# Weight-preparation block: butterfly subtractions shared between Vector and Pool, attention weight scaling moved to Scalar, output-bias matmul and small reductions reordered

A Trainium2 kernel in raw Bass, reviewed for correctness before it was run.

## The reference

~~~python
import numpy as np
import jax
import jax.numpy as jnp
def _softmax(x, axis=-1):
    return jax.nn.softmax(x, axis=axis)
def _gelu(x):
    return jax.nn.gelu(x, approximate=True)
def _silu(x):
    return jax.nn.silu(x)
def _sigmoid(x):
    return jax.nn.sigmoid(x)
def _layernorm(x, axis=-1, eps=1e-05):
    m = jnp.mean(x, axis=axis, keepdims=True)
    v = jnp.var(x, axis=axis, keepdims=True)
    return (x - m) / jnp.sqrt(v + eps)
def _scatter_add(tgt, idx, src, axis=0):
    return tgt.at[idx].add(src)
def _segment_sum(src, seg, n):
    return jax.ops.segment_sum(src, seg, n)
kernel_name = 'mk_sandwich_d1_jaxref_r4_36db59'
def setup_inputs(seed: int=0):
    np.random.seed(seed)
    _w = jnp.asarray
    def _L0_attn_setup():
        import jax, jax.numpy as jnp
        import numpy as np
        D_IN = 512
        D_OUT = 512
        N_HEADS = 16
        D_KV_COMP = 128
        D_ROPE = 32
        D_HEAD = D_OUT // N_HEADS
        SPLIT = D_HEAD - D_ROPE
        B, S = (2, 512)
        def _rotary_cos_sin(seq_len):
            inv_freq = 1.0 / 10000.0 ** (jnp.arange(0, D_ROPE, 2, dtype=jnp.float32) / D_ROPE)
            freqs = jnp.arange(seq_len, dtype=jnp.float32)[:, None] * inv_freq[None, :]
            emb = jnp.concatenate([freqs, freqs], axis=-1)
            cos = jnp.cos(emb)[None, :, None, :]
            sin = jnp.sin(emb)[None, :, None, :]
            return (cos, sin)
        def _apply_rotary(t, cos, sin):
            t1, t2 = jnp.split(t, 2, axis=-1)
            rot = jnp.concatenate([-t2, t1], axis=-1)
            return t * cos + rot * sin
        def _reference_tuple_inner(x, W_dkv, b_dkv, W_dq, b_dq, W_uk, b_uk, W_uv, b_uv, W_uq, b_uq, W_qr, b_qr, W_kr, b_kr, W_o, b_o):
            B_, S_, _ = x.shape
            c_kv = x @ W_dkv + b_dkv
            k = (c_kv @ W_uk + b_uk).reshape(B_, S_, N_HEADS, SPLIT)
            v = (c_kv @ W_uv + b_uv).reshape(B_, S_, N_HEADS, D_HEAD)
            c_q = x @ W_dq + b_dq
            q_base = (c_q @ W_uq + b_uq).reshape(B_, S_, N_HEADS, SPLIT)
            q_rot = (c_q @ W_qr + b_qr).reshape(B_, S_, N_HEADS, D_ROPE)
            cos, sin = _rotary_cos_sin(S_)
            q_rot = _apply_rotary(q_rot, cos, sin)
            k_rot = _apply_rotary((x @ W_kr + b_kr).reshape(B_, S_, N_HEADS, D_ROPE), cos, sin)
            q = jnp.concatenate([q_base, q_rot], axis=-1)
            k = jnp.concatenate([k, k_rot], axis=-1)
            scores = jnp.einsum('bqhd,bkhd->bhqk', q, k) / jnp.sqrt(jnp.float32(D_HEAD))
            attn = jax.nn.softmax(scores, axis=-1)
            out = jnp.einsum('bhqk,bkhd->bqhd', attn, v)
            out = out.reshape(B_, S_, N_HEADS * D_HEAD) @ W_o + b_o
            return (out, c_kv, k_rot)
        key = jax.random.key(seed)
        ks = jax.random.split(key, 16)
        sd = lambda fan_in: 1.0 / np.sqrt(fan_in)
        def lin(k, fan_in, fan_out):
            kw, kb = jax.random.split(k)
            W = jax.random.uniform(kw, (fan_in, fan_out), jnp.float32, -sd(fan_in), sd(fan_in))
            b = jax.random.uniform(kb, (fan_out,), jnp.float32, -sd(fan_in), sd(fan_in))
            return (W, b)
        W_dkv, b_dkv = lin(ks[0], D_OUT, D_KV_COMP)
        W_dq, b_dq = lin(ks[1], D_OUT, D_KV_COMP)
        W_uk, b_uk = lin(ks[2], D_KV_COMP, N_HEADS * SPLIT)
        W_uv, b_uv = lin(ks[3], D_KV_COMP, N_HEADS * D_HEAD)
        W_uq, b_uq = lin(ks[4], D_KV_COMP, N_HEADS * SPLIT)
        W_qr, b_qr = lin(ks[5], D_KV_COMP, N_HEADS * D_ROPE)
        W_kr, b_kr = lin(ks[6], D_IN, N_HEADS * D_ROPE)
        W_o, b_o = lin(ks[7], N_HEADS * D_HEAD, D_OUT)
        x = jax.random.normal(ks[8], (B, S, D_IN), jnp.float32)
        return dict(x=x, W_dkv=W_dkv, b_dkv=b_dkv, W_dq=W_dq, b_dq=b_dq, W_uk=W_uk, b_uk=b_uk, W_uv=W_uv, b_uv=b_uv, W_uq=W_uq, b_uq=b_uq, W_qr=W_qr, b_qr=b_qr, W_kr=W_kr, b_kr=b_kr, W_o=W_o, b_o=b_o)
    _L0_attn_in = _L0_attn_setup()
    def _L0_ffn_setup():
        import jax, jax.numpy as jnp
        import numpy as np
        HIDDEN = 512
        INTER = 2048
        SCALE = 64.0
        def fwht(x):
            orig_shape = x.shape
            n = orig_shape[-1]
            x = x.reshape(-1, n)
            h = 1
            while h < n:
                x = x.reshape(-1, n // (2 * h), 2, h)
                a, b = (x[:, :, 0, :], x[:, :, 1, :])
                x = jnp.stack([a + b, a - b], axis=2).reshape(-1, n)
                h *= 2
            return (x / jnp.sqrt(jnp.asarray(n, x.dtype))).reshape(orig_shape)
        key = jax.random.key(seed)
        ks = jax.random.split(key, 8)
        inp = jax.random.normal(ks[0], (4, 512, HIDDEN), dtype=jnp.float32)
        SU_ug = jnp.where(jax.random.bernoulli(ks[1], 0.5, (HIDDEN,)), 1.0, -1.0).astype(jnp.float32)
        SU_dp = jnp.where(jax.random.bernoulli(ks[2], 0.5, (INTER,)), 1.0, -1.0).astype(jnp.float32)
        Wscale_ug = jax.random.uniform(ks[3], (2 * INTER,), jnp.float32, 0.5, 1.5)
        Wscale_dp = jax.random.uniform(ks[4], (HIDDEN,), jnp.float32, 0.5, 1.5)
        W_up = jax.random.normal(ks[5], (INTER, HIDDEN), dtype=jnp.float32) * 0.02
        W_gate = jax.random.normal(ks[6], (INTER, HIDDEN), dtype=jnp.float32) * 0.02
        W_down = jax.random.normal(ks[7], (HIDDEN, INTER), dtype=jnp.float32) * 0.02
        return {'input': inp, 'SU_ug': SU_ug, 'SU_dp': SU_dp, 'Wscale_ug': Wscale_ug, 'Wscale_dp': Wscale_dp, 'W_up': W_up, 'W_gate': W_gate, 'W_down': W_down}
    _L0_ffn_in = _L0_ffn_setup()
    _d = {'L0_attn_x': _L0_attn_in['x'], 'L0_attn_W_dkv': _L0_attn_in['W_dkv'], 'L0_attn_b_dkv': _L0_attn_in['b_dkv'], 'L0_attn_W_dq': _L0_attn_in['W_dq'], 'L0_attn_b_dq': _L0_attn_in['b_dq'], 'L0_attn_W_uk': _L0_attn_in['W_uk'], 'L0_attn_b_uk': _L0_attn_in['b_uk'], 'L0_attn_W_uv': _L0_attn_in['W_uv'], 'L0_attn_b_uv': _L0_attn_in['b_uv'], 'L0_attn_W_uq': _L0_attn_in['W_uq'], 'L0_attn_b_uq': _L0_attn_in['b_uq'], 'L0_attn_W_qr': _L0_attn_in['W_qr'], 'L0_attn_b_qr': _L0_attn_in['b_qr'], 'L0_attn_W_kr': _L0_attn_in['W_kr'], 'L0_attn_b_kr': _L0_attn_in['b_kr'], 'L0_attn_W_o': _L0_attn_in['W_o'], 'L0_attn_b_o': _L0_attn_in['b_o'], 'L0_ffn_SU_ug': _L0_ffn_in['SU_ug'], 'L0_ffn_SU_dp': _L0_ffn_in['SU_dp'], 'L0_ffn_Wscale_ug': _L0_ffn_in['Wscale_ug'], 'L0_ffn_Wscale_dp': _L0_ffn_in['Wscale_dp'], 'L0_ffn_W_up': _L0_ffn_in['W_up'], 'L0_ffn_W_gate': _L0_ffn_in['W_gate'], 'L0_ffn_W_down': _L0_ffn_in['W_down']}
    _x0 = _d['L0_attn_x']
    _d['L0_attn_x'] = jax.random.normal(jax.random.fold_in(jax.random.key(seed), 1), (8, 512, 512), dtype=_x0.dtype)
    del _x0
    return _d
def reference(L0_attn_x, L0_attn_W_dkv, L0_attn_b_dkv, L0_attn_W_dq, L0_attn_b_dq, L0_attn_W_uk, L0_attn_b_uk, L0_attn_W_uv, L0_attn_b_uv, L0_attn_W_uq, L0_attn_b_uq, L0_attn_W_qr, L0_attn_b_qr, L0_attn_W_kr, L0_attn_b_kr, L0_attn_W_o, L0_attn_b_o, L0_ffn_SU_ug, L0_ffn_SU_dp, L0_ffn_Wscale_ug, L0_ffn_Wscale_dp, L0_ffn_W_up, L0_ffn_W_gate, L0_ffn_W_down):
    def _L0_attn_ref(x, W_dkv, b_dkv, W_dq, b_dq, W_uk, b_uk, W_uv, b_uv, W_uq, b_uq, W_qr, b_qr, W_kr, b_kr, W_o, b_o):
        import jax, jax.numpy as jnp
        import numpy as np
        D_IN = 512
        D_OUT = 512
        N_HEADS = 16
        D_KV_COMP = 128
        D_ROPE = 32
        D_HEAD = D_OUT // N_HEADS
        SPLIT = D_HEAD - D_ROPE
        B, S = (2, 512)
        def _rotary_cos_sin(seq_len):
            inv_freq = 1.0 / 10000.0 ** (jnp.arange(0, D_ROPE, 2, dtype=jnp.float32) / D_ROPE)
            freqs = jnp.arange(seq_len, dtype=jnp.float32)[:, None] * inv_freq[None, :]
            emb = jnp.concatenate([freqs, freqs], axis=-1)
            cos = jnp.cos(emb)[None, :, None, :]
            sin = jnp.sin(emb)[None, :, None, :]
            return (cos, sin)
        def _apply_rotary(t, cos, sin):
            t1, t2 = jnp.split(t, 2, axis=-1)
            rot = jnp.concatenate([-t2, t1], axis=-1)
            return t * cos + rot * sin
        def _reference_tuple_inner(x, W_dkv, b_dkv, W_dq, b_dq, W_uk, b_uk, W_uv, b_uv, W_uq, b_uq, W_qr, b_qr, W_kr, b_kr, W_o, b_o):
            B_, S_, _ = x.shape
            c_kv = x @ W_dkv + b_dkv
            k = (c_kv @ W_uk + b_uk).reshape(B_, S_, N_HEADS, SPLIT)
            v = (c_kv @ W_uv + b_uv).reshape(B_, S_, N_HEADS, D_HEAD)
            c_q = x @ W_dq + b_dq
            q_base = (c_q @ W_uq + b_uq).reshape(B_, S_, N_HEADS, SPLIT)
            q_rot = (c_q @ W_qr + b_qr).reshape(B_, S_, N_HEADS, D_ROPE)
            cos, sin = _rotary_cos_sin(S_)
            q_rot = _apply_rotary(q_rot, cos, sin)
            k_rot = _apply_rotary((x @ W_kr + b_kr).reshape(B_, S_, N_HEADS, D_ROPE), cos, sin)
            q = jnp.concatenate([q_base, q_rot], axis=-1)
            k = jnp.concatenate([k, k_rot], axis=-1)
            scores = jnp.einsum('bqhd,bkhd->bhqk', q, k) / jnp.sqrt(jnp.float32(D_HEAD))
            attn = jax.nn.softmax(scores, axis=-1)
            out = jnp.einsum('bhqk,bkhd->bqhd', attn, v)
            out = out.reshape(B_, S_, N_HEADS * D_HEAD) @ W_o + b_o
            return (out, c_kv, k_rot)
        return _reference_tuple_inner(x, W_dkv, b_dkv, W_dq, b_dq, W_uk, b_uk, W_uv, b_uv, W_uq, b_uq, W_qr, b_qr, W_kr, b_kr, W_o, b_o)[0]
    def _L0_ffn_ref(input, SU_ug, SU_dp, Wscale_ug, Wscale_dp, W_up, W_gate, W_down):
        import jax, jax.numpy as jnp
        import numpy as np
        HIDDEN = 512
        INTER = 2048
        SCALE = 64.0
        def fwht(x):
            orig_shape = x.shape
            n = orig_shape[-1]
            x = x.reshape(-1, n)
            h = 1
            while h < n:
                x = x.reshape(-1, n // (2 * h), 2, h)
                a, b = (x[:, :, 0, :], x[:, :, 1, :])
                x = jnp.stack([a + b, a - b], axis=2).reshape(-1, n)
                h *= 2
            return (x / jnp.sqrt(jnp.asarray(n, x.dtype))).reshape(orig_shape)
        n = SU_ug.shape[0]
        x = input.reshape(-1, n)
        x = fwht(x * SU_ug) / SCALE
        x_up = x @ W_up.T * (Wscale_ug[:INTER] * SCALE)
        x_gate = x @ W_gate.T * (Wscale_ug[INTER:] * SCALE)
        x = jax.nn.silu(x_gate) * x_up
        x = fwht(x * SU_dp) / SCALE
        x = x @ W_down.T * (Wscale_dp * SCALE)
        return x.reshape(input.shape)
    x = L0_attn_x
    x = x + _layernorm(_L0_attn_ref(_layernorm(x, axis=-1), L0_attn_W_dkv, L0_attn_b_dkv, L0_attn_W_dq, L0_attn_b_dq, L0_attn_W_uk, L0_attn_b_uk, L0_attn_W_uv, L0_attn_b_uv, L0_attn_W_uq, L0_attn_b_uq, L0_attn_W_qr, L0_attn_b_qr, L0_attn_W_kr, L0_attn_b_kr, L0_attn_W_o, L0_attn_b_o), axis=-1)
    x = x + _layernorm(_L0_ffn_ref(_layernorm(x, axis=-1), L0_ffn_SU_ug, L0_ffn_SU_dp, L0_ffn_Wscale_ug, L0_ffn_Wscale_dp, L0_ffn_W_up, L0_ffn_W_gate, L0_ffn_W_down), axis=-1)
    return x
_drawn_inputs = setup_inputs
def setup_inputs(seed=0):
    import zlib
    import numpy as np
    out = dict(_drawn_inputs(seed))
    spreads = {}
    factors = {'L0_attn_b_dq': 32.013, 'L0_attn_b_qr': 8.0, 'L0_attn_b_kr': 28.73}
    for name, (base, spread) in spreads.items():
        noise = np.random.default_rng([zlib.crc32(name.encode()), seed]).standard_normal(out[name].shape)
        drawn = base * np.exp(spread * noise) if base else spread * noise
        out[name] = jnp.asarray(drawn.astype(out[name].dtype))
    for name, factor in factors.items():
        out[name] = (out[name] * factor).astype(out[name].dtype)
    return out
~~~

## The kernel before

This version passed the check below.

Parts that the change does not touch are left out, as marked.

~~~python
from contextlib import ExitStack
import numpy as np
import concourse.bass as bass
from concourse import mybir
F32 = mybir.dt.float32
F16 = mybir.dt.float16
U32 = mybir.dt.uint32
ALU = mybir.AluOpType
ACT = mybir.ActivationFunctionType
AX = mybir.AxisListType
RMAX = bass.bass_isa.ReduceOp.max
P = 128
NB, S, D = 8, 512, 512
T = S // P
KT = D // P
NH, DH = 16, 32
HG = P // DH
NG = NH // HG
INTER = 2048
NJ = INTER // P
HALF = 256
STACK = 3 * DH
EPS = 1e-5
PASSES = ((0, 0), (0, 1), (1, 0))
W_TOP = 16.0
D_TOP = 256.0
Q_SHIFT, K_SHIFT = 2.0 ** -17, 2.0 ** -4
V_SHIFT = 2.0 ** -12
MAX_SHIFT = 2.0 ** 15
H_SHIFT = 2.0 ** -14
ROW_SHIFT = 2.0 ** 12
A_KR, A_O, A_DQ, A_DKV, A_QR, A_UV, A_N = 0, 4, 8, 9, 10, 11, 12
# ... lines 33 to 42 left out
FILL = (
# ... lines 44 to 90 left out
PLAN = att_steps()
ATT = [s for s in PLAN if isinstance(s, tuple)]
FFN = ffn_steps()
AHEAD = sum(s for s in PLAN[PLAN.index("NEXT"):] if isinstance(s, int))
BOTH = weave(PLAN, FFN, AHEAD)
HEAD = [(d, s) for d, s in BOTH if d == 0]
REST = [(0, s) for s in FFN[AHEAD:]]
ITEMS = [s for s in ATT if s[0] in ("ln1", "c", "v", "proj", "stack", "smax", "maxrow", "st", "o", "ln2")]
ITEM = {s: n for n, s in enumerate(ITEMS)}
IPB = len(ITEMS) // 2
assert len(ITEMS) % 2 == 0
SCRATCH = [s for s in ATT if s[0] in ("xn", "proj", "norm", "on")]
SCR = {s: n for n, s in enumerate(SCRATCH)}
NS = len(SCRATCH)
NST = NG * 2 * T * 2
NAV = NG * 2 * T
def setup_block(nc, a, ps, ps16, sem, sb, w):
    with ExitStack() as stage:
# ... lines 109 to 140 left out
        s_up, s_gate, s_down = sem("s_up"), sem("s_gate"), sem("s_down")
        s_own = sem("s_own")
        s_pool = sem("s_pool")
        s_upmax = sem("s_upmax")
        s_max, s_maxall = sem("s_max"), sem("s_maxall")
        s_bo, s_scales = sem("s_bo"), sem("s_scales")
        s_scaled, s_hi, s_lo = sem("s_scaled"), sem("s_hi"), sem("s_lo")
        s_add, s_sub = sem("s_add"), sem("s_sub")
        s_tp, s_tc, s_hp = sem("s_tp"), sem("s_tc"), sem("s_hp")
        s_whi, s_wlo = sem("s_whi"), sem("s_wlo")
        s_factors = sem("s_factors")
        s_dscaled = sem("s_dscaled")
        attr = w["att_raw"]
        down = w["down_raw"].rearrange("p a n -> p (a n)")
        down_t = nat[0]
        CH = 4
        chunks = [(m, c) for m in range(3) for c in range(CH)]
        def natural(m, c):
            if m == 2:
                return down[:, c * INTER:(c + 1) * INTER]
            return nat[m][:, 4 * c:4 * c + 4, :].rearrange("p i n -> p (i n)")
        def stages(m):
            return [(1, 2), (2, 1)] if m < 2 else [(1, 8), (2, 4), (4, 2), (8, 1)]
        def halves(t, m, h):
            n = 2048 // (2 * h * P)
            r = t.rearrange("p (n r q) -> p n r q", n=n, r=2)
            return r[:, :, 0, :], r[:, :, 1, :]
        block = stage.enter_context(nc.Block())
        @block.sync
        def _(sp):
            sp.dma_start(attr[:, A_KR:A_KR + KT, :], a["W_kr"].rearrange("(k p) n -> p k n", p=P)).then_inc(s_attw, 16)
            sp.dma_start(attr[:, A_O:A_O + KT, :], a["W_o"].rearrange("(k p) n -> p k n", p=P)).then_inc(s_attw, 16)
            sp.dma_start(attr[:, A_DQ, :].rearrange("p (k n) -> p k n", k=KT),
                         a["W_dq"].rearrange("(k p) n -> p k n", p=P)).then_inc(s_attw, 16)
            sp.dma_start(attr[:, A_DKV, :].rearrange("p (k n) -> p k n", k=KT),
                         a["W_dkv"].rearrange("(k p) n -> p k n", p=P)).then_inc(s_attw, 16)
            sp.dma_start(attr[:, A_QR, :], a["W_qr"]).then_inc(s_attw, 16)
            sp.dma_start(attr[:, A_UV, :], a["W_uv"]).then_inc(s_attw, 16)
            for m, (name, s) in enumerate((("W_up", s_up), ("W_gate", s_gate))):
                src = a[name].rearrange("(i p) n -> p i n", p=P)
                for c in range(CH):
                    sp.dma_start(nat[m][:, 4 * c:4 * c + 4, :], src[:, 4 * c:4 * c + 4, :]).then_inc(s, 16)
            src = a["W_down"].rearrange("(o p) n -> p o n", p=P)
            for c in range(CH):
                sp.dma_start(natural(2, c), src[:, c, :]).then_inc(s_down, 16)
        @block.gpsimd
        def _(pool):
            nc.gpsimd.memset(ident32[:], 0.0).then_inc(s_pool, 1)
            nc.gpsimd.memset(w["ident"][:], 0.0).then_inc(s_pool, 1)
            pool.wait_ge(s_pool, 2)
            for t in (ident32, w["ident"]):
                nc.gpsimd.affine_select(out=t[:], in_=t[:], compare_op=ALU.not_equal, fill=1.0, base=0,
                                        pattern=[[-1, P]], channel_multiplier=1).then_inc(s_pool, 1)
            k = 0
            def differences(m):
                nonlocal k
                for c in range(CH):
                    if m < 2:
                        pool.wait_ge((s_up, s_gate)[m], 16 * CH)
                    if k == 0:
                        pool.wait_ge(s_upmax, 1)
                    for i, (h, _) in enumerate(stages(m)):
                        src, dst = (natural(m, c), fly[:]) if i % 2 == 0 else (fly[:], natural(m, c))
                        if k:
                            pool.wait_ge(s_add, k)
                            pool.wait_ge(s_sub, k)
                        x0, x1 = halves(src, m, h)
                        nc.gpsimd.tensor_tensor(halves(dst, m, h)[1], x0, x1, ALU.subtract).then_inc(s_sub, 1)
                        k += 1
            differences(0)
            pool.wait_ge(s_max, 1)
            nc.gpsimd.partition_all_reduce(m_all[:, 0:C_N], m_own[:, 0:C_N], P, RMAX).then_inc(s_maxall, 1)
            differences(1)
            pool.wait_ge(s_add, k)
            pool.wait_ge(s_scales, 1)
            for n in range(A_N):
                col = C_KR if n < A_O else C_O if n < A_DQ else {A_DQ: C_DQ, A_DKV: C_DKV, A_QR: C_QR, A_UV: C_UV}[n]
                if n == 0:
                    pool.wait_ge(s_sub, k)
                nc.gpsimd.tensor_scalar(split32[:, n % 2, :], attr[:, n, :], scale[:, col:col + 1], None,
                                        ALU.mult).then_inc(s_scaled, 1)
                pool.wait_ge(s_scaled, n + 1)
                pool.wait_ge(s_hi, n + 1)
                nc.gpsimd.tensor_tensor(w["att_w"][:, n, 1, :], split32[:, n % 2, :], w["att_w"][:, n, 0, :],
                                        ALU.subtract).then_inc(s_lo, 1)
            pool.wait_ge(s_lo, A_N)
            differences(2)
        @block.scalar
        def _(sc):
            for dst, name in ((b512[:, 0, :], "b_kr"), (b512[:, 1, :], "b_qr"), (bo, "b_o")):
                sc.dma_start(dst, a[name].partition_broadcast(P)).then_inc(s_bias, 16)
            small = [(b_uv_col[:], a["b_uv"].rearrange("(k p) -> p k", p=P)),
                     (c_raw[:, 0:1], a["b_dq"].rearrange("(p o) -> p o", o=1)),
                     (c_raw[:, 1:2], a["b_dkv"].rearrange("(p o) -> p o", o=1)),
                     (su_ug[:], a["SU_ug"].rearrange("(k p) -> p k", p=P)),
                     (su_dp[:], a["SU_dp"].rearrange("(k p) -> p k", p=P)),
                     (ws_up[:], a["Wscale_ug"][0:INTER].rearrange("(k p) -> p k", p=P)),
                     (ws_gate[:], a["Wscale_ug"][INTER:2 * INTER].rearrange("(k p) -> p k", p=P)),
                     (ws_dp[:], a["Wscale_dp"].rearrange("(k p) -> p k", p=P)),
                     (w["rope"][:], a["rope"].rearrange("i (t p) d -> p i t d", p=P)),
                     (had[:], a["had"])]
            for dst, src in small:
                sc.dma_start(dst, src, allow_slow_non_contiguous=True).then_inc(s_small, 16)
            sc.wait_ge(s_down, 16 * CH)
            sc.wait_ge(s_small, 16 * 10)
            for c in range(CH):
                nc.scalar.activation(natural(2, c), natural(2, c), ACT.Copy, scale=ws_dp[:, c:c + 1]).then_inc(s_dscaled, 1)
            hp = 0
            tc = 0
            def rotated(n_tiles, fac, dst):
                nonlocal hp
                for i in range(n_tiles):
                    sc.wait_ge(s_hp, hp + 1)
                    nc.scalar.activation(dst(i)[0], ps[:, 4 + hp % 4, :], ACT.Copy, scale=fac(i)).then_inc(s_whi, 1)
                    hp += 1
            sc.wait_ge(s_factors, 1)
            for n, (m, c) in enumerate(chunks):
                if n == 4:
                    sc.wait_ge(s_scales, 1)
                for q in range(4):
                    sc.wait_ge(s_tp, tc + 1)
                    if m < 2:
                        if tc >= 4:
                            sc.wait_ge(s_hp, tc - 3)
                        dst = hadT[:, q * 512:(q + 1) * 512]
                    else:
                        dst = down_t[:, 4 * q:4 * q + 4, c * P:(c + 1) * P]
                    src = ps[:, tc % 4, :] if m < 2 else ps[:, tc % 4, :].rearrange("p (i n) -> p i n", i=4)
                    nc.scalar.activation(dst, src, ACT.Copy).then_inc(s_tc, 1)
                    tc += 1
                    if 3 <= n < 6:
                        i = (n - 3) * 4 + q
                        sc.wait_ge(s_scaled, i + 1)
                        nc.scalar.activation(w["att_w"][:, i, 0, :], split32[:, i % 2, :], ACT.Copy).then_inc(s_hi, 1)
                if m < 2:
                    wt, f = ((w["up_w"], up_f), (w["gate_w"], gate_f))[m]
                    rotated(4, lambda i: f[:, i:i + 1], lambda i: (wt[:, i, 0, c * 512:(c + 1) * 512],))
            rotated(NJ, lambda i: down_f[:, i:i + 1], lambda i: (w["down_w"][:, i, 0, :],))
        @block.tensor
        def _(pe):
            pe.wait_ge(s_attw, 16 * 6)
            pe.wait_ge(s_bo, 1)
            for k in range(KT):
                mm = nc.tensor.matmul(ps[:, 7, :], b_uv_rep[:, k, :], attr[:, A_O + k, :], start=k == 0, stop=k == KT - 1)
            mm.then_inc(s_bo, 1)
            pe.wait_ge(s_pool, 4)
            pe.wait_ge(s_small, 16 * 10)
            tr = hp = 0
            done = 0
            for m, c in chunks:
                done += len(stages(m))
                pe.wait_ge(s_add, done)
                pe.wait_ge(s_sub, done)
                for q in range(4):
                    if tr >= 4:
                        pe.wait_ge(s_tc, tr - 3)
                    for i in range(4):
                        blk = (i * 4 + q) if m < 2 else (q * 4 + i)
                        mm = nc.tensor.transpose(ps[:, tr % 4, i * P:(i + 1) * P], natural(m, c)[:, blk * P:(blk + 1) * P],
                                                 ident32[:])
                    mm.then_inc(s_tp, 1)
                    tr += 1
                if m < 2:
                    for q in range(4):
                        pe.wait_ge(s_tc, tr - 3 + q)
                        if hp == 3:
                            pe.wait_ge(s_scales, 1)
                        if hp >= 4:
                            pe.wait_ge(s_wlo, hp - 3)
                        nc.tensor.matmul(ps[:, 4 + hp % 4, :], had[:], hadT[:, q * 512:(q + 1) * 512],
                                         start=True, stop=True).then_inc(s_hp, 1)
                        hp += 1
            for i in range(NJ):
                pe.wait_ge(s_tc, 48)
                pe.wait_ge(s_wlo, hp - 3)
                nc.tensor.matmul(ps[:, 4 + hp % 4, :], had[:], down_t[:, i, :],
                                 start=True, stop=True).then_inc(s_hp, 1)
                hp += 1
        @block.vector
        def _(dve):
            chain = [0]
            def link(ins):
                chain[0] += 1
                ins.then_inc(s_own, 1)
                dve.wait_ge(s_own, chain[0])
            ts, tt_, stt = nc.vector.tensor_scalar, nc.vector.tensor_tensor, nc.vector.scalar_tensor_tensor
            def biggest(out_, in_, ax=AX.X):
                link(nc.vector.tensor_reduce(out_, in_, ax, ALU.max, apply_absolute_value=True))
            link(nc.vector.memset(w["ones"][:], 1.0))
            for pick, rows, value in ((w["pick_q"], (0, 64), ROW_SHIFT), (w["pick_k"], (32, 96), 1.0)):
                link(nc.vector.memset(pick[:], 0.0))
                for r in rows:
                    link(nc.vector.memset(pick[r:r + 1, :], value))
            link(nc.vector.memset(m_own[:], 0.0))
            link(nc.vector.memset(one[:], 1.0))
            dve.wait_ge(s_small, 16 * 10)
            dve.wait_ge(s_bias, 16 * 3)
            for k in range(KT):
                link(ts(b_uv_rep[:, k, :], had[:], 0.0, b_uv_col[:, k:k + 1], ALU.mult, ALU.add))
            nc.vector.memset(one[:], 1.0).then_inc(s_bo, 1)
            link(tt_(prod[:], ws_up[:], ws_gate[:], ALU.mult))
            link(tt_(prod[:], prod[:], su_dp[:], ALU.mult))
            dve.wait_ge(s_attw, 16 * 6)
            for col, lo, n in ((C_KR, A_KR, KT), (C_O, A_O, KT), (C_DQ, A_DQ, 1), (C_DKV, A_DKV, 1), (C_QR, A_QR, 1),
                               (C_UV, A_UV, 1)):
                biggest(m_own[:, col:col + 1], attr[:, lo:lo + n, :].rearrange("p k n -> p (k n)"))
            biggest(m_own[:, C_SU:C_SU + 1], su_ug[:])
            biggest(m_own[:, C_PROD:C_PROD + 1], prod[:])
            biggest(m_own[:, C_CB:C_CB + 1], c_raw[:])
            for i in range(2):
                biggest(m_bias[:, i:i + 1], b512[:, i, :])
            k = 0
            def sums(m, c):
                nonlocal k
                for i, (h, _) in enumerate(stages(m)):
                    src, dst = (natural(m, c), fly[:]) if i % 2 == 0 else (fly[:], natural(m, c))
                    dve.wait_ge(s_sub, k)
                    dve.wait_ge(s_add, k)
                    x0, x1 = halves(src, m, h)
                    tt_(halves(dst, m, h)[0], x0, x1, ALU.add).then_inc(s_add, 1)
                    k += 1
            dve.wait_ge(s_up, 16 * CH)
            biggest(m_own[:, C_UP:C_UP + 1], nat[0][:].rearrange("p i n -> p (i n)"))
            nc.vector.memset(one[:], 1.0).then_inc(s_upmax, 1)
            for c in range(CH):
                sums(0, c)
            dve.wait_ge(s_gate, 16 * CH)
            biggest(m_own[:, C_GATE:C_GATE + 1], nat[1][:].rearrange("p i n -> p (i n)"))
            dve.wait_ge(s_dscaled, CH)
            biggest(m_own[:, C_DOWN:C_DOWN + 1], down)
            nc.vector.memset(one[:], 1.0).then_inc(s_max, 1)
            dve.wait_ge(s_maxall, 1)
            def scale_of(col, top):
                cs = slice(col, col + 1)
                link(ts(bound[:, cs], bound[:, cs], 1e-30, None, ALU.max))
                link(ts(bound[:, cs].bitcast(U32), bound[:, cs].bitcast(U32), 0x7F800000, None, ALU.bitwise_and))
                link(nc.vector.reciprocal(inv[:, cs], bound[:, cs]))
                link(ts(scale[:, cs], inv[:, cs], top, None, ALU.mult))
            def sc1(col):
                return scale[:, col:col + 1]
            for col, other in ((C_UP, C_SU), (C_GATE, C_SU), (C_DOWN, C_PROD)):
                link(tt_(bound[:, col:col + 1], m_all[:, col:col + 1], m_all[:, other:other + 1], ALU.mult))
                scale_of(col, D_TOP if col == C_DOWN else W_TOP)
            for f, src, col, n in ((up_f, su_ug, C_UP, D), (gate_f, su_ug, C_GATE, D), (down_f, prod, C_DOWN, INTER)):
                link(ts(f[:], src[:], sc1(col), float(n) ** -0.5, ALU.mult, ALU.mult))
            nc.vector.memset(one[:], 1.0).then_inc(s_factors, 1)
            link(ts(m_bias[:, 2:3], sc1(C_UP), sc1(C_GATE), sc1(C_DOWN), ALU.mult, ALU.mult))
            link(ts(m_bias[:, 2:3], m_bias[:, 2:3], 2.0 * H_SHIFT, None, ALU.mult))
            link(ts(w["eps_f"][:], m_bias[:, 2:3], m_bias[:, 2:3], EPS, ALU.mult, ALU.mult))
            for col in (C_DQ, C_DKV):
                link(stt(out=bound[:, col:col + 1], in0=m_all[:, C_CB:C_CB + 1], scalar=1.0 / D,
                         in1=m_all[:, col:col + 1], op0=ALU.mult, op1=ALU.max))
                scale_of(col, W_TOP)
            link(stt(out=bound[:, C_KR:C_KR + 1], in0=m_bias[:, 0:1], scalar=1.0 / D, in1=m_all[:, C_KR:C_KR + 1],
                     op0=ALU.mult, op1=ALU.max))
            scale_of(C_KR, W_TOP)
# ... lines 397 to 400 left out
            scale_of(C_UV, W_TOP)
            dve.wait_ge(s_bo, 2)
            link(tt_(bo, bo, ps[:, 7, :], ALU.add))
            biggest(m_bias[:, 3:4], bo)
# ... lines 405 to 408 left out
            link(tt_(w["c_bias"][:], c_raw[:], scale[:, C_DQ:C_DKV + 1], ALU.mult))
            def bias_rows(dst, src, rows, factor1, factor2):
                link(ts(src, src, factor1, factor2, ALU.mult, ALU.mult))
                link(nc.vector.tensor_copy(parts[:, 0:256].bitcast(F16), src))
# ... lines 413 to 427 left out
            link(ts(w["half_gate"][:], ws_gate[:], bound[:, C_GATE:C_GATE + 1], 0.5 / W_TOP, ALU.mult, ALU.mult))
            nc.vector.memset(one[:], 1.0).then_inc(s_scales, 1)
            hp = 0
            def rotated_low(n_tiles, fac, dst):
                nonlocal hp
                for i in range(n_tiles):
                    hi, lo = dst(i)
                    dve.wait_ge(s_whi, hp + 1)
                    stt(out=lo, in0=ps[:, 4 + hp % 4, :], scalar=fac(i), in1=hi, op0=ALU.mult,
                        op1=ALU.subtract).then_inc(s_wlo, 1)
                    hp += 1
            def up_low(m, c):
# ... lines 440 to 449 left out
            up_low(1, 0)
            dve.wait_ge(s_lo, A_N)
            for c in range(CH):
                sums(2, c)
# ... lines 454 to 456 left out
def program(nc, a, out, y_dram):
    ctx = ExitStack()
    with ctx:
        def sb(name, shape, dt, where=ctx):
            return where.enter_context(nc.sbuf_tensor(name, shape, dt))
        def sem(name):
            return ctx.enter_context(nc.semaphore(name))
        ps = ctx.enter_context(nc.psum_tensor("ps", [P, 8, 512], F32))
# ... lines 465 to 629 left out
        @block.tensor
        def _(pe):
            pe.wait_ge(primed, 1)
            pe.wait_ge(tok_init, 3)
            def item(b, step, *after):
                k = bank(step)
                pe.wait_ge(freed[k], (b + 1) * IPB + ITEM[step] // 2)
                other = [ITEM[s] // 2 + 1 for s in after if bank(s) != k]
                if other:
                    pe.wait_ge(freed[1 - k], (b + 1) * IPB + max(other))
                return k
            def transposes(b, step, split):
                k = item(b, step)
                pe.wait_ge(*of(scr_free, NS, b, SCR[split]))
                for part in range(2):
                    for kt in range(KT):
                        col = (part * KT + kt) * P
                        mm = nc.tensor.transpose(work16[k][:, col:col + P], nhl[:, part, kt * P:(kt + 1) * P], ident[:])
                mm.then_inc(filled[k], 1)
            def ln1(b, t):
                transposes(b, ("ln1", t), ("xn", t))
            def ln2(b, t):
                transposes(b, ("ln2", t), ("on", t))
            def c(b, w):
                step = ("c", w)
                k = item(b, step, ("ln1", T - 2), ("ln1", T - 1))
                for kt in range(KT):
                    for n, (pw, px) in enumerate(PASSES):
                        mm = nc.tensor.matmul(work[k], att_w[:, A_DQ + w, pw, kt * P:(kt + 1) * P], xT[:, px, kt, :],
                                              start=kt == n == 0, stop=kt == KT - 1 and n == 2)
                mm.then_inc(filled[k], 1)
            def v_(b, t):
                step = ("v", t)
                k = item(b, step, ("c", 1))
                for n, (pc, pw) in enumerate(PASSES):
                    mm = nc.tensor.matmul(work[k], cT[:, 1, pc, t * P:(t + 1) * P], att_w[:, A_UV, pw, :],
                                          start=n == 0, stop=n == 2)
                mm.then_inc(filled[k], 1)
            def proj(b, g, w):
                step = ("proj", g, w)
# ... lines 670 to 675 left out
                for t in range(T):
                    for kt in range(KT if w == 0 else 1):
                        for pa, pw in PASSES:
                            lhs = xT[:, pa, kt, t * P:(t + 1) * P] if w == 0 else cT[:, 0, pa, t * P:(t + 1) * P]
                            tile = A_KR + kt if w == 0 else A_QR
                            mm = nc.tensor.matmul(work[k][:, t * P:(t + 1) * P], lhs, att_w[:, tile, pw, cols],
                                                  start=False, stop=True, skip_group_check=True)
                mm.then_inc(filled[k], 1)
            def stack(b, g, w, j):
                step = ("stack", g, w, j)
                k = item(b, step)
                pe.wait_ge(*of(scr_free, NS, b, SCR[("proj", g, w)]))
                for hh in range(2):
                    for t in range(T):
                        col = (hh * T + t) * P
                        mm = nc.tensor.transpose(work16[k][0:STACK, col:col + P], tok[:, w, t, 2 * j + hh, :], ident[:])
                mm.then_inc(filled[k], 1)
            def smax(b, g, h, t):
                step = ("smax", g, h, t)
# ... lines 695 to 697 left out
            def maxrow(b, g, j):
                step = ("maxrow", g, j)
                k = item(b, step)
                pe.wait_ge(*of(neg_max, NG, b, g))
                for hh in range(2):
                    for t in range(T):
                        col = (hh * T + t) * P
                        mm = nc.tensor.transpose(work16[k][STACK:P, col:col + P], mtok[:, t, 2 * j + hh, :], ident[:])
                mm.then_inc(filled[k], 1)
            def st(b, g, u, j):
                step = ("st", g, u, j)
                k = item(b, step, *[("maxrow", g, j)] * (u == 0))
                kt, qh = divmod(u, 2)
                for hh in range(2):
                    mm = nc.tensor.matmul(work[k][:, hh * HALF:(hh + 1) * HALF], kT[:, 2 * j + hh, kt * P:(kt + 1) * P],
                                          qT[:, 2 * j + hh, qh * HALF:(qh + 1) * HALF], start=True, stop=True)
                mm.then_inc(filled[k], 1)
            def av(b, g, u):
                kt, qh = divmod(u, 2)
                n = g * 2 * T + u
                for j in range(2):
                    pe.wait_ge(*of(p_lo[j], NAV, b, n))
                if u == 0:
                    pe.wait_ge(*of(o_freed, NG, b, g - 1))
                    s = ("v", T - 1)
                    pe.wait_ge(freed[bank(s)], fill(b, s))
                q = slice(qh * HALF, (qh + 1) * HALF)
                for i, (pv, pp) in enumerate(PASSES):
# ... lines 726 to 730 left out
                for pp in range(2):
                    for h in range(HG):
                        mm = nc.tensor.matmul(den_acc[h * DH:(h + 1) * DH, q], ones[:], pr[:, n % 2, pp, h, :],
                                              start=u == 0 and pp == 0, stop=True, skip_group_check=True)
                mm.then_inc(av_done, 1)
            def o(b, t):
                step = ("o", t)
                k = item(b, step)
                pe.wait_ge(*of(scr_free, NS, b, SCR[("norm", NG - 1)]))
                nc.tensor.matmul(work[k], pick_q[:], bias_o[:], start=True, stop=False)
                for g in range(NG):
                    for n, (po, pw) in enumerate(PASSES):
                        mm = nc.tensor.matmul(work[k], oT[:, g, po, t * P:(t + 1) * P], att_w[:, A_O + g, pw, :],
                                              start=False, stop=g == NG - 1 and n == 2)
                mm.then_inc(filled[k], 1)
            def down(b, f):
                hf, j = divmod(f, NJ)
                pe.wait_ge(*of(h_lo, 2 * NJ, b, f))
                for tt in range(2):
                    if j == 0:
                        pe.wait_ge(*of(fin_done, T, b, 2 * hf + tt - 2))
                    for n, (ph, pw) in enumerate(PASSES):
                        mm = nc.tensor.matmul(down_ps[tt], hid[:, f % 2, ph, tt * P:(tt + 1) * P], down_w[:, j, pw, :],
                                              start=j == n == 0, stop=j == NJ - 1 and n == 2)
                mm.then_inc(down_done, 1)
            def product(b, f, half, weights):
                hf, j = divmod(f, NJ)
# ... lines 758 to 764 left out
            def gate(b, f):
                if f % NJ == 0:
                    tiles = [("ln2", 2 * (f // NJ) + i) for i in range(2)]
                    for s in tiles:
                        pe.wait_ge(freed[bank(s)], fill(b, s))
                pe.wait_ge(*of(f_freed, 2 * NJ, b, f - 2))
                product(b, f, 0, gate_w)
            def up(b, f):
# ... lines 773 to 775 left out
        @block.scalar
        def _(sc):
            sc.wait_ge(primed, 1)
            sc.wait_ge(tok_init, 3)
            def got(b, step):
                k = bank(step)
                sc.wait_ge(filled[k], fill(b, step))
                return k
            def high(out_, in_, b, step):
                nc.scalar.activation(out_, in_, ACT.Copy).then_inc(part_hi, 1)
            before = {}
            tiles = [st_ for st_ in ATT if st_[0] in ("ln1", "ln2")]
            for n, tile in enumerate(tiles):
                before[tile] = (tiles[n - 1], 0 if n else -1)
            def normed_high(b, t, name, ready):
                sc.wait_ge(*of(ready, T, b, t))
                s, delta = before[name, t]
                sc.wait_ge(filled[bank(s)], fill(b + delta, s))
                high(nhl[:, 0, :], scr[:, t % 2, :], b, None)
            def xn(b, t):
# ... lines 796 to 802 left out
            def v_(b, t):
                k = got(b, ("v", t))
                sc.wait_ge(*of(av_done, NAV, b - 1, NAV - 1))
                nc.scalar.activation(v[:, t, 0, :], work[k], ACT.Copy, scale=V_SHIFT).then_inc(cv_hi, 1)
            def proj(b, g, w):
                sc.wait_ge(*of(rope_sum, 2 * NG, b, 2 * g + w))
                s, bb = (("stack", g - 1, w, 1), b) if g else (("stack", NG - 1, w, 1), b - 1)
                sc.wait_ge(filled[bank(s)], fill(bb, s))
                dst = tok[:, w].rearrange("p t h (r d) -> p (t h) r d", r=3)
                dst = dst[:, :, 0:3:2, :] if w == 0 else dst[:, :, 0:2, :]
                src = scr[:, 0, :].rearrange("p (n r d) -> p n r d", r=1, d=DH).to_broadcast([P, T * HG, 2, DH])
                nc.scalar.activation(dst, src, ACT.Copy).then_inc(part_hi, 1)
            def stack(b, g, w, j):
                step = ("stack", g, w, j)
                k = got(b, step)
                nc.scalar.activation((kT, qT)[w][0:STACK, 2 * j:2 * j + 2, :].rearrange("p h s -> p (h s)"),
                                     work16[k][0:STACK, :], ACT.Copy).then_inc(freed[k], 1)
            def maxrow(b, g, j):
                step = ("maxrow", g, j)
                k = got(b, step)
                nc.scalar.activation(qT[STACK:P, 2 * j:2 * j + 2, :].rearrange("p h s -> p (h s)"),
                                     work16[k][STACK:P, :], ACT.Copy).then_inc(freed[k], 1)
            def st(b, g, u, j):
                step = ("st", g, u, j)
                k = got(b, step)
                n = (g * 2 * T + u) * 2 + j
                sc.wait_ge(*of(p_lo[j], NAV, b, n // 2 - 1))
                nc.scalar.activation(p32[:, j, :], work[k], ACT.Exp, scale=exp_scale[:, 0:1]).then_inc(freed[k], 1)
            def norm(b, g):
                step = ("norm", g)
                sc.wait_ge(*of(o_freed, NG, b, g))
                s = ("o", T - 1)
                sc.wait_ge(filled[bank(s)], fill(b - 1, s))
                high(oT[:, g, 0, :], scr[:, 0, :], b, step)
            def h_high(b, f):
                sc.wait_ge(*of(f_freed, 2 * NJ, b, f))
                sc.wait_ge(*of(down_done, 2 * NJ, b, f - 2))
                nc.scalar.activation(hid[:, f % 2, 0, :], act[:, f % 2, :], ACT.Copy).then_inc(h_hi, 1)
            def up(b, f):
                sc.wait_ge(*of(f_filled, 2 * NJ, b, f))
                sc.wait_ge(*of(h_lo, 2 * NJ, b, f - 2))
                nc.scalar.activation(act[:, f % 2, :], ffn_ps[f % 2][:, 0:HALF], ACT.Tanh,
                                     scale=half_gate[:, f % NJ:f % NJ + 1]).then_inc(tanh_done, 1)
                if f:
                    h_high(b, f - 1)
# ... lines 848 to 853 left out
        def _(dve):
# ... lines 855 to 865 left out
            def tied(b, key, ins):
# ... lines 867 to 869 left out
                dve.wait_ge(own_sem[kind], (b + 1) * n + key[1] + 1)
            def stats(b, kind, n, src, st_, mv_, t, eps):
                tied(b, (kind + "a", n), nc.vector.bn_stats(st_[:, t, :], src))
                nc.vector.memset(carry[:], 0.0)
                tied(b, (kind + "b", n), nc.vector.bn_aggr(mv_[:, t, :], st_[:, t, :]))
                row = dict(x=0, o=1, y=2, f=3)[kind]
                done = dict(x=x_var, o=oy_var, y=y_var, f=f_var)[kind]
                nc.vector.tensor_scalar(ve[:, row, t:t + 1], mv_[:, t, 1:2], eps, None, ALU.add).then_inc(done, 1)
            def x(b, t):
                k = t % 2
                dve.wait_ge(*of(x_in[k], 16 * T, b, 16 * (t // 2) + 15))
                stats(b, "x", t, xt[:, k, :], st1, mv1, t, EPS)
            def xn(b, t):
# ... lines 883 to 885 left out
                nc.vector.tensor_scalar(scr[:, k, :], xt[:, k, :], mv1[:, t, 0:1], rs[:, 0, t:t + 1],
                                        ALU.subtract, ALU.mult).then_inc(ln1_norm, 1)
            def ln1(b, t):
                k2 = got(b, ("ln1", t))
                nc.vector.tensor_copy(xT[:, :, :, t * P:(t + 1) * P],
                                      work16[k2].rearrange("p (a k n) -> p a k n", a=2, k=KT)).then_inc(freed[k2], 1)
            def c(b, w):
                k = got(b, ("c", w))
                dve.wait_ge(*of(cv_hi, 2 + T, b, w))
                nc.vector.scalar_tensor_tensor(out=cT[:, w, 1, :], in0=work[k], scalar=c_bias[:, w:w + 1],
                                               in1=cT[:, w, 0, :], op0=ALU.add, op1=ALU.subtract).then_inc(freed[k], 1)
            def v_(b, t):
                k = got(b, ("v", t))
                dve.wait_ge(*of(cv_hi, 2 + T, b, 2 + t))
                nc.vector.scalar_tensor_tensor(out=v[:, t, 1, :], in0=work[k], scalar=V_SHIFT, in1=v[:, t, 0, :],
                                               op0=ALU.mult, op1=ALU.subtract).then_inc(freed[k], 1)
            def proj(b, g, w):
                step = ("proj", g, w)
# ... lines 904 to 911 left out
            def smax(b, g, h, t):
# ... lines 913 to 915 left out
                if (h, t) == (HG - 1, T - 1):
# ... lines 917 to 920 left out
                    nc.vector.scalar_tensor_tensor(out=mtok[:, :, :, 1], in0=mx[:], scalar=-1.0 / MAX_SHIFT,
                                                   in1=mtok[:, :, :, 0], op0=ALU.mult,
                                                   op1=ALU.subtract).then_inc(neg_max, 1)
            def st(b, g, u, j):
                s = ("st", g, u, j)
# ... lines 926 to 931 left out
                if j == 1:
                    dve.wait_ge(*of(p_hi, NST, b, 2 * m + 1))
                    nc.vector.tensor_tensor(lo, p32[:, j, :], hi, ALU.subtract).then_inc(p_lo[1], 1)
            def norm(b, g):
                dve.wait_ge(*of(av_done, NAV, b, (g + 1) * 2 * T - 1))
# ... lines 937 to 943 left out
            def oy(b, t):
# ... lines 945 to 950 left out
                nc.vector.scalar_tensor_tensor(out=xt[:, kx, :], in0=work[k], scalar=rs[:, 1, t:t + 1],
                                               in1=xt[:, kx, :], op0=ALU.mult, op1=ALU.add).then_inc(freed[k], 1)
                dve.wait_ge(freed[k], fill(b, step))
                nc.vector.tensor_scalar(xt[:, kx, :], xt[:, kx, :], nmr[:, 1, t:t + 1], None,
# ... lines 955 to 1046 left out
_PRE = {"x": "L0_attn_x"} | {n: "L0_attn_" + n for n in (
# ... lines 1048 to 1059 left out
def kernel(**inputs):
# ... lines 1061 to 1065 left out
    for name, x in data.items():
        arrays[f"in_{name}"] = x
        args[name] = nc.dram_tensor(f"in_{name}", x.shape, mybir.dt.from_np(x.dtype), kind="ExternalInput").ap()
    out = nc.dram_tensor("out_0", (NB, S, D), F32, kind="ExternalOutput").ap()
    y = nc.dram_tensor("y_mid", (NB, S, D), F32, kind="Internal").ap()
# ... lines 1071 to 1074 left out
~~~

## The change

The setup block should take less time by balancing its engines. Vector now computes the first third of each butterfly difference and Pool the rest. The scaling of the attention weights into `split32` moves from Pool to Scalar, which already produces their fp16 high parts. The `b_uv` by `W_o` matmul and the reductions over small vectors move later, so that Vector and PE start on `W_up` sooner.

~~~diff
--- before.py
+++ after.py
@@ -164,8 +164,11 @@
         def halves(t, m, h):
             n = 2048 // (2 * h * P)
             r = t.rearrange("p (n r q) -> p n r q", n=n, r=2)
             return r[:, :, 0, :], r[:, :, 1, :]
+        def butterfly(m, c, i, h):
+            src, dst = (natural(m, c), fly[:]) if i % 2 == 0 else (fly[:], natural(m, c))
+            return *halves(src, m, h), *halves(dst, m, h), h * P // 3
         block = stage.enter_context(nc.Block())
         @block.sync
         def _(sp):
             sp.dma_start(attr[:, A_KR:A_KR + KT, :], a["W_kr"].rearrange("(k p) n -> p k n", p=P)).then_inc(s_attw, 16)
@@ -199,28 +202,20 @@
                         pool.wait_ge((s_up, s_gate)[m], 16 * CH)
                     if k == 0:
                         pool.wait_ge(s_upmax, 1)
                     for i, (h, _) in enumerate(stages(m)):
-                        src, dst = (natural(m, c), fly[:]) if i % 2 == 0 else (fly[:], natural(m, c))
                         if k:
                             pool.wait_ge(s_add, k)
                             pool.wait_ge(s_sub, k)
-                        x0, x1 = halves(src, m, h)
-                        nc.gpsimd.tensor_tensor(halves(dst, m, h)[1], x0, x1, ALU.subtract).then_inc(s_sub, 1)
+                        x0, x1, _, diff, cut = butterfly(m, c, i, h)
+                        nc.gpsimd.tensor_tensor(diff[:, :, cut:], x0[:, :, cut:], x1[:, :, cut:],
+                                                ALU.subtract).then_inc(s_sub, 1)
                         k += 1
             differences(0)
             pool.wait_ge(s_max, 1)
             nc.gpsimd.partition_all_reduce(m_all[:, 0:C_N], m_own[:, 0:C_N], P, RMAX).then_inc(s_maxall, 1)
             differences(1)
-            pool.wait_ge(s_add, k)
-            pool.wait_ge(s_scales, 1)
             for n in range(A_N):
-                col = C_KR if n < A_O else C_O if n < A_DQ else {A_DQ: C_DQ, A_DKV: C_DKV, A_QR: C_QR, A_UV: C_UV}[n]
-                if n == 0:
-                    pool.wait_ge(s_sub, k)
-                nc.gpsimd.tensor_scalar(split32[:, n % 2, :], attr[:, n, :], scale[:, col:col + 1], None,
-                                        ALU.mult).then_inc(s_scaled, 1)
-                pool.wait_ge(s_scaled, n + 1)
                 pool.wait_ge(s_hi, n + 1)
                 nc.gpsimd.tensor_tensor(w["att_w"][:, n, 1, :], split32[:, n % 2, :], w["att_w"][:, n, 0, :],
                                         ALU.subtract).then_inc(s_lo, 1)
             pool.wait_ge(s_lo, A_N)
@@ -269,23 +264,26 @@
                     nc.scalar.activation(dst, src, ACT.Copy).then_inc(s_tc, 1)
                     tc += 1
                     if 3 <= n < 6:
                         i = (n - 3) * 4 + q
+                        col = C_KR if i < A_O else C_O if i < A_DQ else (C_DQ, C_DKV, C_QR, C_UV)[i - A_DQ]
+                        if i == 0:
+                            sc.wait_ge(s_scales, 1)
+                            sc.wait_ge(s_add, 4 * CH)
+                            sc.wait_ge(s_sub, 4 * CH)
+                        if i >= 2:
+                            sc.wait_ge(s_lo, i - 1)
+                        nc.scalar.activation(split32[:, i % 2, :], attr[:, i, :], ACT.Copy,
+                                             scale=scale[:, col:col + 1]).then_inc(s_scaled, 1)
                         sc.wait_ge(s_scaled, i + 1)
                         nc.scalar.activation(w["att_w"][:, i, 0, :], split32[:, i % 2, :], ACT.Copy).then_inc(s_hi, 1)
                 if m < 2:
                     wt, f = ((w["up_w"], up_f), (w["gate_w"], gate_f))[m]
                     rotated(4, lambda i: f[:, i:i + 1], lambda i: (wt[:, i, 0, c * 512:(c + 1) * 512],))
             rotated(NJ, lambda i: down_f[:, i:i + 1], lambda i: (w["down_w"][:, i, 0, :],))
         @block.tensor
         def _(pe):
-            pe.wait_ge(s_attw, 16 * 6)
-            pe.wait_ge(s_bo, 1)
-            for k in range(KT):
-                mm = nc.tensor.matmul(ps[:, 7, :], b_uv_rep[:, k, :], attr[:, A_O + k, :], start=k == 0, stop=k == KT - 1)
-            mm.then_inc(s_bo, 1)
             pe.wait_ge(s_pool, 4)
-            pe.wait_ge(s_small, 16 * 10)
             tr = hp = 0
             done = 0
             for m, c in chunks:
                 done += len(stages(m))
@@ -299,8 +297,16 @@
                         mm = nc.tensor.transpose(ps[:, tr % 4, i * P:(i + 1) * P], natural(m, c)[:, blk * P:(blk + 1) * P],
                                                  ident32[:])
                     mm.then_inc(s_tp, 1)
                     tr += 1
+                if (m, c) == (0, 0):
+                    pe.wait_ge(s_attw, 16 * 6)
+                    pe.wait_ge(s_small, 16 * 10)
+                    pe.wait_ge(s_bo, 1)
+                    for k in range(KT):
+                        mm = nc.tensor.matmul(ps[:, 7, :], b_uv_rep[:, k, :], attr[:, A_O + k, :], start=k == 0,
+                                              stop=k == KT - 1)
+                    mm.then_inc(s_bo, 1)
                 if m < 2:
                     for q in range(4):
                         pe.wait_ge(s_tc, tr - 3 + q)
                         if hp == 3:
@@ -332,41 +338,41 @@
                 for r in rows:
                     link(nc.vector.memset(pick[r:r + 1, :], value))
             link(nc.vector.memset(m_own[:], 0.0))
             link(nc.vector.memset(one[:], 1.0))
-            dve.wait_ge(s_small, 16 * 10)
-            dve.wait_ge(s_bias, 16 * 3)
-            for k in range(KT):
-                link(ts(b_uv_rep[:, k, :], had[:], 0.0, b_uv_col[:, k:k + 1], ALU.mult, ALU.add))
-            nc.vector.memset(one[:], 1.0).then_inc(s_bo, 1)
-            link(tt_(prod[:], ws_up[:], ws_gate[:], ALU.mult))
-            link(tt_(prod[:], prod[:], su_dp[:], ALU.mult))
             dve.wait_ge(s_attw, 16 * 6)
             for col, lo, n in ((C_KR, A_KR, KT), (C_O, A_O, KT), (C_DQ, A_DQ, 1), (C_DKV, A_DKV, 1), (C_QR, A_QR, 1),
                                (C_UV, A_UV, 1)):
                 biggest(m_own[:, col:col + 1], attr[:, lo:lo + n, :].rearrange("p k n -> p (k n)"))
-            biggest(m_own[:, C_SU:C_SU + 1], su_ug[:])
-            biggest(m_own[:, C_PROD:C_PROD + 1], prod[:])
-            biggest(m_own[:, C_CB:C_CB + 1], c_raw[:])
-            for i in range(2):
-                biggest(m_bias[:, i:i + 1], b512[:, i, :])
             k = 0
             def sums(m, c):
                 nonlocal k
                 for i, (h, _) in enumerate(stages(m)):
-                    src, dst = (natural(m, c), fly[:]) if i % 2 == 0 else (fly[:], natural(m, c))
                     dve.wait_ge(s_sub, k)
                     dve.wait_ge(s_add, k)
-                    x0, x1 = halves(src, m, h)
-                    tt_(halves(dst, m, h)[0], x0, x1, ALU.add).then_inc(s_add, 1)
+                    x0, x1, total, diff, cut = butterfly(m, c, i, h)
+                    tt_(diff[:, :, 0:cut], x0[:, :, 0:cut], x1[:, :, 0:cut], ALU.subtract)
+                    tt_(total, x0, x1, ALU.add).then_inc(s_add, 1)
                     k += 1
             dve.wait_ge(s_up, 16 * CH)
             biggest(m_own[:, C_UP:C_UP + 1], nat[0][:].rearrange("p i n -> p (i n)"))
             nc.vector.memset(one[:], 1.0).then_inc(s_upmax, 1)
             for c in range(CH):
                 sums(0, c)
             dve.wait_ge(s_gate, 16 * CH)
             biggest(m_own[:, C_GATE:C_GATE + 1], nat[1][:].rearrange("p i n -> p (i n)"))
+            dve.wait_ge(s_small, 16 * 10)
+            dve.wait_ge(s_bias, 16 * 3)
+            for k in range(KT):
+                link(ts(b_uv_rep[:, k, :], had[:], 0.0, b_uv_col[:, k:k + 1], ALU.mult, ALU.add))
+            nc.vector.memset(one[:], 1.0).then_inc(s_bo, 1)
+            link(tt_(prod[:], ws_up[:], ws_gate[:], ALU.mult))
+            link(tt_(prod[:], prod[:], su_dp[:], ALU.mult))
+            biggest(m_own[:, C_SU:C_SU + 1], su_ug[:])
+            biggest(m_own[:, C_PROD:C_PROD + 1], prod[:])
+            biggest(m_own[:, C_CB:C_CB + 1], c_raw[:])
+            for i in range(2):
+                biggest(m_bias[:, i:i + 1], b512[:, i, :])
             dve.wait_ge(s_dscaled, CH)
             biggest(m_own[:, C_DOWN:C_DOWN + 1], down)
             nc.vector.memset(one[:], 1.0).then_inc(s_max, 1)
             dve.wait_ge(s_maxall, 1)
~~~

## The check

The check is the build for the chip, then a run in the instruction-level simulator with its race detector on. The run must end, and the outputs must be finite and agree with the reference within bounds. The ways it can end:

A. it passes
B. a data race: two accesses to the same memory (SBUF, PSUM or DRAM) that nothing orders, a PSUM bank conflict among them
C. a semaphore race: a wait that different increments can meet, or an increment or clear that is not ordered with a wait and can change what the wait sees
D. deadlock or hang: instructions wait on each other for ever, whether the build finds the cycle, the simulator stops, or the run times out
E. NaN or inf turns up in an output or on the way
F. wrong values: finite, but they differ from the reference by more than the check allows
G. a read of memory that was never written or still holds another tile's data, or an access out of bounds
H. the build refuses the kernel: no space, an operand or instruction that the hardware rules do not allow, or a check of the builder such as low-precision accumulation
I. the chip stops the program with an error

## The review, before the run

**Butterfly split (least trusted).** `butterfly` returns x0, x1, total, diff and `cut = h * P // 3`, which is 42, 85, 170 or 341 for h = 1, 2, 4, 8. Each half is `h*P` wide: 128, 256, 512 or 1024. Vector writes `diff[:, :, 0:cut]` and Pool writes `diff[:, :, cut:]`, so the parts are disjoint and cover the half.

Vector's subtract carries no semaphore. Only the following `tt_(total, x0, x1, ADD).then_inc(s_add, 1)` signals. Pool and PE therefore rely on the add's completion implying the subtract's completion. Vector is a strict FIFO queue (PSUM page of the Trainium skill). The accepted version already leans on in-order execution: PE signals only its last transpose, and Vector rewrites `one` with only later links between. The subtract and the add do not overlap in what they write. The next stage waits on both `s_sub, k` and `s_add, k`, which also covers reads of a source about to be overwritten.

**Counts.** There is still one `s_add` and one `s_sub` per stage: 8 for up, 8 for gate, 16 for down. PE's `done` and Pool's and Vector's `k` stay in step. At k = 0 Pool still waits for `s_upmax`.

**`split32`.** The old Pool code waited for all up and gate butterflies before writing it, so it probably shares bytes with `fly`. Scalar now waits for `s_scales`, then `s_add` and `s_sub` at `4 * CH` = 16, which is exactly 4·2 + 4·2 stages.
- Reuse: at tile i ≥ 2 Scalar waits `s_lo, i - 1`, so Pool's subtract i−2 has finished reading the same slot.
- Pool waits `s_hi, n + 1`, which follows Scalar's own `s_scaled` wait, so both operands are ready.
- Pool and Vector wait for `s_lo, A_N` before the down butterflies write `fly` again.

**Deadlock.** Scalar stops at n = 3, q = 0, after its `s_tc` increment. The old code stopped there too, on `s_scaled`, which Pool gave only after `s_add` 16, `s_sub` 16 and `s_scales`. The dependency is the same, now direct. In the tile loop, Scalar's tile i needs Pool's tile i−2, which needs Scalar's `s_hi` i−1, so it advances.

**Moved bias matmul.** PE does the four groups of transposes of chunk (0,0) without any `s_tc` wait (`tr` < 4), then waits for `s_bo` 1. Vector reaches that after `sums(0, *)`, which needs only Pool and DMA. Vector's later `s_bo` 2 wait needs PE alone. `s_factors` and `s_max` do not depend on PE. No cycle.

**PSUM bank 7.** The matmul writes it and Vector reads it after `s_bo` 2. PE's `hp == 3` rewrite still waits for `s_scales`, which follows that read. Transposes stay in banks 0–3.

**Inputs.** The first transposes need `ident32` (`s_pool` 4) and butterflied data. `had` is first read after the moved `s_small` wait. Scalar's reads of `attr` follow `s_attw` through Vector and `s_scales`. If `att_raw` shares bytes with `att_w`, Scalar's and Pool's writes still follow the bias matmul and their own tile's read.

**Reductions.** `C_SU`, `C_PROD`, `C_CB` and the `m_bias` columns are still filled before they are used, the `m_own` ones before `s_max`. Their `s_small` and `s_bias` waits moved with them.

**Unseen allocations.** If `b_uv_rep` shared bytes with `hadT`, Scalar could now write there before PE has read it, because `s_tp` precedes the matmul. Nothing visible suggests this sharing.

**Numerics and build.** The scales are powers of two, so a Scalar Copy with `scale=scale[:, col:col + 1]` gives the same fp32 values. That operand form is already used for `ws_dp`. The index `(C_DQ, C_DKV, C_QR, C_UV)[i - A_DQ]` matches tiles 8–11. Slices are fp32, in SBUF, start at partition 0, and are never empty.

Chances: A 88%, B 6%, C 1%, D 2%, E 0.5%, F 1%, G 0.5%, H 0.7%, I 0.3%.

Forecast: A.

## The result

The version failed with a data race.

~~~text
RaceCondition: Single-core race (core 0)
READ(fly) without proper synchronization with prior op WRITE(fly) which is DVE instruction #132, but this READ is only synchronized with DVE instructions through #129.
Prior Instruction I-1182 : DVE TensorTensor out=[dt.float32@fly_set:[[2048, 128], [256, 8], [1, 128]]] in=[dt.float32@nat1_set:[[8192, 128], [256, 8], [1, 128]], dt.float32@nat1_set+128:[[8192, 128], [256, 8], [1, 128]]] op=AluOpType.add  update:S[s_add]++1
Current Instruction I-1185 : DVE TensorTensor wait:S[s_add]>=4 out=[dt.float32@nat1_set+256:[[8192, 128], [512, 4], [1, 85]]] in=[dt.float32@fly_set:[[2048, 128], [512, 4], [1, 85]], dt.float32@fly_set+256:[[2048, 128], [512, 4], [1, 85]]] op=AluOpType.subtract 
~~~

## The repair

A later version passed the same check. Against the failing version:

~~~diff
--- before.py
+++ after.py
@@ -356,20 +356,20 @@
             dve.wait_ge(s_up, 16 * CH)
             biggest(m_own[:, C_UP:C_UP + 1], nat[0][:].rearrange("p i n -> p (i n)"))
             nc.vector.memset(one[:], 1.0).then_inc(s_upmax, 1)
             for c in range(CH):
                 sums(0, c)
             dve.wait_ge(s_gate, 16 * CH)
             biggest(m_own[:, C_GATE:C_GATE + 1], nat[1][:].rearrange("p i n -> p (i n)"))
             dve.wait_ge(s_small, 16 * 10)
             dve.wait_ge(s_bias, 16 * 3)
-            for k in range(KT):
-                link(ts(b_uv_rep[:, k, :], had[:], 0.0, b_uv_col[:, k:k + 1], ALU.mult, ALU.add))
+            for i in range(KT):
+                link(ts(b_uv_rep[:, i, :], had[:], 0.0, b_uv_col[:, i:i + 1], ALU.mult, ALU.add))
             nc.vector.memset(one[:], 1.0).then_inc(s_bo, 1)
             link(tt_(prod[:], ws_up[:], ws_gate[:], ALU.mult))
             link(tt_(prod[:], prod[:], su_dp[:], ALU.mult))
             biggest(m_own[:, C_SU:C_SU + 1], su_ug[:])
             biggest(m_own[:, C_PROD:C_PROD + 1], prod[:])
             biggest(m_own[:, C_CB:C_CB + 1], c_raw[:])
             for i in range(2):
                 biggest(m_bias[:, i:i + 1], b512[:, i, :])
             dve.wait_ge(s_dscaled, CH)
~~~

## Why

The fault is a reused name. In the Vector block, `sums` counts butterfly stages in `k` through `nonlocal k`, so it shares the variable that `k = 0` sets in the enclosing function. The change moved this loop from above `k = 0` to below `sums(0, c)`:

`for k in range(KT): link(ts(b_uv_rep[:, k, :], ...))`

This loop rebinds the same `k`. In its old place the following `k = 0` wiped out the effect. In its new place it destroys the running count.

**Arithmetic.** `stages(0)` has two entries and `CH` is 4, so `sums(0, c)` leaves `k` at 8. The loop over `KT` = 4 leaves it at 3.

The gate stages, eight in all, then wait for `s_sub` and `s_add` at 3 to 10. They should wait at 8 to 15. The down stages would wait at 11 to 26 in place of 16 to 31.

Vector's own up stages have already raised `s_add` to 8 and have waited for `s_sub` up to 7, so the first gate waits hold nothing back.

**The message.** In gate chunk 0, stage 0 (h = 1) reads `nat[1]` and adds into `fly`. That is the prior instruction, with `in=[dt.float32@nat1_set...` and an output step of 256.

Stage 1 (h = 2) has `cut` = 256 // 3 = 85. Its subtract reads `fly` and `fly+256` in runs of 85 and writes `nat1_set+256`. That is the current instruction, and it carries `wait:S[s_add]>=4`. With the counter intact the wait would be 9, which is the increment made by the stage 0 add.

A threshold of 4 belongs to the up matrix. No other wait orders this read after the add, so the detector reports DVE #132 as not covered.

The columns read, 0–84 and 256–340 of each 512, lie wholly in halves that Vector's stage 0 add wrote. That is why the report names a Vector instruction and not a Pool one. Vector's full-width add of the same stage would also read Pool's differences behind the same low waits. No run reached that report.

**The repair.** It renames the loop variable to `i` in `for i in range(KT):` and in the two index expressions below it. `k` then stays 8 across the loop and every later threshold is right again. This restores the real waits, so it cures the fault and does not merely silence the check. It adds no wait and no semaphore.

The repair leaves everything else in the change as it was: the Vector/Pool split at `cut`, the Vector subtract that carries no increment of its own, Scalar's production of `split32`, and the moved PE matmul. The repaired version passed with all of them, so none of them caused this failure.

**Not settled.** The call of `sums` for the gate matrix is in left-out lines; the tensor name `nat1_set` and the threshold of 4 place it. Which instruction is #129, and which wait gives coverage up to it, cannot be counted out from the printed code.

## On a chip

It could do harm on a chip (not run). The Trainium skill's page on VectorE reports that a Vector instruction which reads what the one directly before it wrote, with no semaphore wait between them, can see stale data. By the code, the low `s_sub` thresholds also let Vector read differences that Pool, a separate engine, has not yet written, so the gate and down weights could come out wrong.

## The review in hindsight

The step that went wrong is under **Counts**: "PE's `done` and Pool's and Vector's `k` stay in step." The review counted semaphore increments per stage, and those totals (8, 8, 16) are right. It then assumed that Vector's `k` advances only inside `sums`, and did not follow the variable through the function.

The diff and the kernel's listing print all that was needed. `nonlocal k` stands in `sums`, and the added `for k in range(KT):` comes after `sums(0, c)` and binds the same name in the enclosing function. Writing down `k` line by line gives 0, 8, then 3, and the next waits are visibly too low.

Under **Reductions** the review looked at the moved block only for its data and its `s_small` and `s_bias` waits. It did not look at the names the block binds.

The section marked as least trusted dwelt on the unsignalled Vector subtract. That subtract survives unchanged in the version that passed. Its assurance that "The next stage waits on both `s_sub, k` and `s_add, k`" quoted the wait without computing the value of `k`. B was given 6%, with no mechanism that matches this one.

## What to carry to other kernels

When a loop moves within a Python function that builds a kernel, check the names it binds as well as the data it touches. A loop that runs while a semaphore count is live, and whose variable shares that count's name, silently shifts the later waits computed from it. Compute the actual thresholds at the first trip after the moved code and compare them with the increments already made. A threshold that was passed long ago orders nothing later than the increment that met it, even though a wait still stands before the instruction.
